# Transformer layer: causal attention, top-8 expert mixing, residuals and normalisations

A Trainium2 kernel in raw Bass, and a series of changes to it. Each change is traced through the code, then its result is given.

The kernel runs 64 attention units, one per batch and head, as eight iterations of eight units, while each engine works through its own instruction list. The attention's float32 operands are split into high and low halves; the tensor engine forms scores, transposes, value products and output projections in PSUM, `act` and `dve` copy and split them, and `pool` scales weights and probabilities. From iteration 2 on, each iteration also finishes one 128-token tile on lane 0: attention normalisation, residual, router, top-8 choice, mix and output, for tiles 0 to 5. Tile 5's closing mix and output steps on `dve` and `pool`, and tiles 6 and 7 on lanes 1 and 2, follow the last unit. Counting semaphores order the engines: most steps wait for a count derived from their unit, tile or head number.

## The inputs

The reference program's inputs, by name, type and shape:

~~~text
L0_attn_x: float32 [4, 256, 256]
L0_attn_W_Q: float32 [16, 128, 256]
L0_attn_W_K: float32 [16, 128, 256]
L0_attn_W_V: float32 [16, 128, 256]
L0_attn_W_O: float32 [16, 256, 128]
L0_ffn_router_weight: float32 [64, 256]
L0_ffn_router_bias: float32 [64]
L0_ffn_expert_bias: float32 [64, 256]
~~~

## The kernel

This version passes the check below. Parts that the changes do not touch are left out, as marked.

~~~python
from contextlib import ExitStack
import concourse.bass as bass
from concourse import mybir
F32 = mybir.dt.float32
F16 = mybir.dt.float16
ALU = mybir.AluOpType
ACT = mybir.ActivationFunctionType
AX = mybir.AxisListType.X
P = 128
B, SEQ, D = 4, 256, 256
HEADS, DH = 16, 128
EXPERTS, TOP_K = 64, 8
KD = D // P
TILES = B * SEQ // P
UNITS = B * HEADS
ITER = 8
LAST = UNITS // ITER - 1
WCOLS = 3 * D + D
QW, KW, VW, OW = 0, D, 2 * D, 3 * D
STAGE = 8
EARLY = 4
EPS = 1e-5
NEG = -1.0e9
X_SCALE = 8.0
W_SCALE = 64.0
QKV_DOWN = 0.125
QKV_SCALE = X_SCALE * W_SCALE * QKV_DOWN
P_SCALE = 16384.0
Z_DOWN = 1.0 / 16384.0
A_SCALE = QKV_SCALE * W_SCALE
S_SCALE = float(DH) ** -0.5 / QKV_SCALE ** 2
MASK = NEG / S_SCALE
HUGE = 3.0e38
STRUCK = -3.0e38
def is_int(v):
    return isinstance(v, int)
def positive(count):
    return not is_int(count) or count > 0
def in_register(eng, count):
    return count if is_int(count) else eng.to_reg(count)
def layer_kernel(nc, x, weights, router_w, router_b, expert_b, out):
    x_dram = x.rearrange("(t p) d -> p t d", p=P)
    out_dram = out.rearrange("(t p) d -> p t d", p=P)
    with ExitStack() as ctx:
        def sb(name, shape, dt):
            return ctx.enter_context(nc.sbuf_tensor(name, shape, dt))
        def pb(name, cols=512):
            return ctx.enter_context(nc.psum_tensor(name, [P, cols], F32))
        def sem(name):
            return ctx.enter_context(nc.semaphore(name))
# ... lines 51 to 101 left out
        y_n = [sb(f"y_n{i}", [P, D], F32) for i in lanes]
        qk_ps = pb("qk_ps")
        v_ps = [pb("v_ps0"), pb("v_ps1")]
        s_ps = pb("s_ps")
        pT_ps = pb("pT_ps")
        z_ps = pb("z_ps")
        o_ps = pb("o_ps")
        aux_ps = [pb("aux_ps"), v_ps[1]]
        last_o = [o_ps, v_ps[0]]
        aux_of_lane = [aux_ps[0], s_ps, aux_ps[1]]
        x_loaded = [sem(f"x_loaded{b}") for b in range(B)]
        w_loaded = [sem(f"w_loaded{h}") for h in range(HEADS)]
        small_loaded = sem("small_loaded")
        out_stored = sem("out_stored")
        consts_cleared = sem("consts_cleared")
        consts_ready = sem("consts_ready")
        attn_cleared = sem("attn_cleared")
        w_hi_by_pool = sem("w_hi_by_pool")
        vo_weights_scaled = sem("vo_weights_scaled")
        vo_weights_low = sem("vo_weights_low")
        probs_scaled = sem("probs_scaled")
        mid_ready = sem("mid_ready")
        y_normed = sem("y_normed")
# ... lines 125 to 176 left out
        def all_units(eng, unit):
            for U in (-2, -1):
                unit(U // ITER, U % ITER)
            for t in (0, 1):
                for k in range(ITER):
                    unit(t, k)
            with eng.Fori(2, LAST) as t:
                for k in range(ITER):
                    unit(t, k)
            for k in range(ITER):
                unit(LAST, k)
            unit(LAST + 1, 0)
        def exists(t, k, ahead):
            return not is_int(t) or 0 <= ITER * t + k + ahead < UNITS
        def is_last(t):
            return is_int(t) and t == LAST
        def number(t, k, ahead=0):
            return t * ITER + (k + ahead)
        def pair_number(t, k):
            return t * (ITER // 2) + k // 2
        X_TILE_AT = {2 * i - 3: i for i in range(2, TILES)}
        def stats(who, lane, src):
            nc.vector.bn_stats(norm_of[f"{who}{lane}"][0][:, :], src).then_inc(stats_of[who], 1)
        def moments(dve, who, lane, count):
            bn6, mv, _, _ = norm_of[f"{who}{lane}"]
            n = in_register(dve, count)
            dve.wait_ge(x_loaded[0], 16)
            dve.wait_ge(stats_of[who], n)
            nc.vector.bn_aggr(mv[:, :], bn6[:, :]).then_inc(moments_of[who], 1)
        def inverse_deviation(pool, who, lane, eps, scale, count):
            _, mv, var, rstd = norm_of[f"{who}{lane}"]
            n = in_register(pool, count)
            pool.wait_ge(consts_ready, 2)
            if who == "mix":
                pool.wait_ge(mix_eps_ready, n)
            pool.wait_ge(moments_of[who], n)
            nc.gpsimd.tensor_scalar(var[:, :], mv[:, 1:2], eps, scale, ALU.add, ALU.mult).then_inc(var_of[who], 1)
            pool.wait_ge(var_of[who], count)
            nc.gpsimd.tensor_tensor(rstd[:, :], var[:, :], minus_half[:, :], ALU.pow).then_inc(rstd_of[who], 1)
        def normalised(dve, who, lane, dst, src, count, done):
            _, mv, _, rstd = norm_of[f"{who}{lane}"]
            dve.wait_ge(rstd_of[who], count)
            nc.vector.tensor_scalar(dst, src, mv[:, 0:1], rstd[:, 0:1], ALU.subtract, ALU.mult).then_inc(done, 1)
        @block.sync
        def _(sp):
            sp.dma_start(x_sb[:, 0:2, :], x_dram[:, 0:2, :]).then_inc(x_loaded[0], 16)
            for h in range(HEADS):
                if h >= STAGE:
                    sp.wait_ge(qk_weights_split, h - STAGE + 1)
                    if h - STAGE < EARLY:
                        sp.wait_ge(vo_weights_split, h - STAGE + 1)
                    else:
                        sp.wait_ge(vo_weights_low, h - STAGE + 1 - EARLY)
                sp.dma_start(w_raw[:, h % STAGE, :], weights[h]).then_inc(w_loaded[h], 16)
                if 1 <= h < B:
                    sp.dma_start(x_sb[:, 2 * h:2 * h + 2, :], x_dram[:, 2 * h:2 * h + 2, :]).then_inc(x_loaded[h], 16)
                if h == B:
                    sp.dma_start(rw_sb[:, :, :], router_w).then_inc(small_loaded, 16)
                    sp.dma_start(rb_sb[:, :], router_b).then_inc(small_loaded, 16)
                    sp.dma_start(eb_sb[:, :], expert_b).then_inc(small_loaded, 16)
            with sp.Fori(0, TILES) as e:
                sp.wait_ge(out_ready, e + 1)
                sp.dma_start(out_dram[:, bass.ds(e, 1), :], out_sb[:, bass.ds(e, 1), :]).then_inc(out_stored, 16)
            sp.wait_ge(out_stored, 16 * TILES)
        @block.gpsimd
        def _(pool):
# ... lines 243 to 248 left out
            def token_rstd(i):
                inverse_deviation(pool, "x", i % 2, EPS, X_SCALE ** -2, i + 1)
# ... lines 251 to 256 left out
            nc.gpsimd.memset(averager[:, :], 1.0 / D).then_inc(consts_ready, 1)
            nc.gpsimd.memset(attn[:, :, :], 0.0).then_inc(attn_cleared, 1)
            for lane in lanes:
                nc.gpsimd.memset(chosen[lane][:, :], 0.0).then_inc(attn_cleared, 1)
            def finish(lane, e, step):
                if step == "attn rstd":
                    inverse_deviation(pool, "attn", lane, EPS * A_SCALE ** 2, 1.0, e + 1)
                if step == "residual":
                    pool.wait_ge(attn_normed, e + 1)
                    nc.gpsimd.tensor_tensor(x_mid[lane][:, :], attn_n[lane][:, :], x_sb[:, e, :],
                                            ALU.add).then_inc(mid_ready, 1)
                if step == "mid rstd":
                    inverse_deviation(pool, "mid", lane, EPS, 1.0, e + 1)
                if step == "mix rstd":
                    inverse_deviation(pool, "mix", lane, mix_eps[lane][:, 0:1], 1.0, e + 1)
                if step == "mix eps":
                    n = in_register(pool, e + 1)
                    pool.wait_ge(consts_ready, 2)
                    pool.wait_ge(expo_ready, n)
                    nc.gpsimd.tensor_scalar(mix_eps[lane][:, :], expo_sum[lane][:, :], expo_sum[lane][:, 0:1], EPS,
                                            ALU.mult, ALU.mult).then_inc(mix_eps_ready, 1)
                if step == "output":
                    _, mv, _, rstd = norm_of[f"mix{lane}"]
                    n = in_register(pool, e + 1)
                    pool.wait_ge(consts_ready, 2)
                    pool.wait_ge(rstd_of["mix"], n)
                    nc.gpsimd.tensor_scalar(mix_shift[:, :], mv[:, 0:1], rstd[:, 0:1], -1.0,
                                            ALU.mult, ALU.mult).then_inc(mix_shift_ready, 1)
                    n = in_register(pool, e + 1)
                    pool.wait_ge(consts_ready, 2)
                    pool.wait_ge(mix_shift_ready, n)
                    nc.gpsimd.tensor_scalar(y_n[lane][:, :], y_sb[lane][:, :], rstd[:, 0:1], mix_shift[:, 0:1],
                                            ALU.mult, ALU.add).then_inc(y_normed, 1)
                    pool.wait_ge(y_normed, e + 1)
                    nc.gpsimd.tensor_tensor(out_sb[:, e, :], y_n[lane][:, :], x_mid[lane][:, :],
                                            ALU.add).then_inc(out_ready, 1)
            STEPS = {1: ("attn rstd", "residual"), 2: ("mid rstd",), 6: ("mix eps",), 7: ("mix rstd", "output")}
            LAST_STEPS = {1: ("attn rstd", "residual"), 2: ("mid rstd",), 7: ("mix eps",)}
            def unit(t, k):
                U = number(t, k)
                if is_int(t) and EARLY <= U + 6 < HEADS:
                    h = U + 6
                    pool.wait_ge(w_loaded[h], 16)
                    nc.gpsimd.tensor_scalar(w_raw[:, h % STAGE, VW:WCOLS], w_raw[:, h % STAGE, VW:WCOLS], W_SCALE,
                                            1.0, ALU.mult, ALU.mult).then_inc(vo_weights_scaled, 1)
                    nc.gpsimd.tensor_scalar(w_hi[:, h, 0:VW], w_raw[:, h % STAGE, 0:VW], W_SCALE, 1.0,
                                            ALU.mult, ALU.mult).then_inc(w_hi_by_pool, 1)
                if exists(t, k, 1) and not (is_int(t) and U + 1 == UNITS - 1):
                    n = in_register(pool, U + 2)
                    pool.wait_ge(consts_ready, 2)
                    pool.wait_ge(sums_inverted, n)
                    s = (k + 1) % 2
                    nc.gpsimd.tensor_scalar(probs[:, s, 0:P], probs[:, s, 0:P], inv_sum[:, s, 0:1], P_SCALE,
                                            ALU.mult, ALU.mult)
                    nc.gpsimd.tensor_scalar(probs[:, s, P:3 * P], probs[:, s, P:3 * P], inv_sum[:, s, 1:2], P_SCALE,
                                            ALU.mult, ALU.mult).then_inc(probs_scaled, 1)
                if is_int(t) and EARLY <= U + 4 < HEADS:
                    h = U + 4
                    pool.wait_ge(vo_weights_high, h + 1 - EARLY)
                    nc.gpsimd.tensor_tensor(w_lo[:, h, VW:WCOLS], w_raw[:, h % STAGE, VW:WCOLS],
                                            w_hi[:, h, VW:WCOLS], ALU.subtract).then_inc(vo_weights_low, 1)
                if is_int(t) and U in X_TILE_AT:
                    token_rstd(X_TILE_AT[U])
                if not is_int(t) or 2 <= t <= LAST:
                    for step in (LAST_STEPS if is_last(t) else STEPS).get(k, ()):
                        finish(0, t - 2, step)
            all_units(pool, unit)
            finish(1, TILES - 2, "attn rstd")
            finish(2, TILES - 1, "attn rstd")
            finish(1, TILES - 2, "mid rstd")
            finish(2, TILES - 1, "mid rstd")
            finish(1, TILES - 2, "mix eps")
            finish(0, TILES - 3, "mix rstd")
            finish(0, TILES - 3, "output")
            finish(2, TILES - 1, "mix eps")
            finish(1, TILES - 2, "mix rstd")
            finish(2, TILES - 1, "mix rstd")
        @block.scalar
        def _(act):
            def weights_high(h, first, end):
                act.wait_ge(w_loaded[h], 16)
                nc.scalar.activation(w_hi[:, h, first:end], w_raw[:, h, first:end], ACT.Copy,
                                     scale=W_SCALE).then_inc(w_hi_by_act, 1)
            def tokens_high(i):
                act.wait_ge(x_turned, i + 1)
                nc.scalar.activation(xT_hi[:, :, i * P:(i + 1) * P],
                                     aux_ps[i == 1][:, 0:D].rearrange("p (c n) -> p c n", c=KD),
                                     ACT.Copy).then_inc(x_hi_done, 1)
            def finish(lane, e, step):
                if step == "copy mid":
                    act.wait_ge(mid_turned, e + 1)
                    nc.scalar.activation(midT[lane][:, :, :],
                                         aux_of_lane[lane][:, 0:D].rearrange("p (c n) -> p c n", c=KD),
                                         ACT.Copy).then_inc(midT_ready, 1)
                if step == "exponentials":
                    act.wait_ge(logit_max_found, e + 1)
                    nc.scalar.activation(expo[lane][:, :], logit[lane][:, :], ACT.Exp, bias=logit_nmax[lane][:, :],
                                         accum_out=expo_sum[lane][:, :]).then_inc(expo_ready, 1)
                if step == "copy chosen":
                    act.wait_ge(chosen_turned, e + 1)
                    nc.scalar.activation(chosenT[lane][:, :], aux_of_lane[lane][:, 320:320 + P],
                                         ACT.Copy).then_inc(chosenT_ready, 1)
            def unit(t, k):
                U = number(t, k)
                in_finish = not is_int(t) or 2 <= t <= LAST
                if exists(t, k, -1):
                    act.wait_ge(z_summed, U)
                    nc.scalar.activation(z_hi[:, (k + 1) % 2, :], z_ps[:, 0:SEQ], ACT.Copy,
                                         scale=Z_DOWN).then_inc(z_hi_done, 1)
                if in_finish and k == 4:
                    finish(0, t - 2, "copy mid")
                if in_finish and k == 7 and not is_last(t):
                    finish(0, t - 2, "copy chosen")
                if exists(t, k, 0):
                    act.wait_ge(probs_turned, U + 1)
                    nc.scalar.activation(pT_hi[:, k % 2, :], pT_ps[:, 0:3 * P], ACT.Copy).then_inc(pT_hi_done, 1)
                if k == 7 and is_last(t):
                    finish(0, t - 2, "copy chosen")
                if exists(t, k, 1):
                    act.wait_ge(neg_max_ready, U + 2)
                    s = (k + 1) % 2
                    nc.scalar.activation(probs[:, s, 0:P], neg_scores[:, s, 0:P], ACT.Exp, bias=neg_max[:, s, 0:1],
                                         scale=-1.0, accum_out=row_sum[:, s, 0:1])
                    nc.scalar.activation(probs[:, s, P:3 * P], neg_scores[:, s, P:3 * P], ACT.Exp,
                                         bias=neg_max[:, s, 1:2], scale=-1.0,
                                         accum_out=row_sum[:, s, 1:2]).then_inc(probs_exped, 1)
                if exists(t, k, 2):
                    act.wait_ge(qk_projected, U + 3)
                    nc.scalar.activation(qk_hi[:, k % 2, :], qk_ps[:, :], ACT.Copy,
                                         scale=QKV_DOWN).then_inc(qk_hi_done, 1)
                if in_finish and k == 5:
                    finish(0, t - 2, "exponentials")
                if is_int(t) and U - 3 in X_TILE_AT:
                    tokens_high(X_TILE_AT[U - 3])
                if k % 2 and exists(t, k, 1):
                    act.wait_ge(v_projected, pair_number(t, k) + 2)
                    nc.scalar.activation(v_hi[:, (k // 2 + 1) % 2, :, :, :],
                                         v_ps[(k // 2 + 1) % 2][:, :].rearrange("p (m h n) -> p m h n", m=2, h=2),
                                         ACT.Copy,
                                         scale=QKV_DOWN).then_inc(v_hi_done, 1)
                if is_int(t) and U < 0:
                    weights_high(U + 4, 0, VW)
                    weights_high(U + 4, VW, WCOLS)
                if is_int(t) and EARLY <= U + 5 < HEADS:
                    h = U + 5
                    act.wait_ge(vo_weights_scaled, h + 1 - EARLY)
                    nc.scalar.activation(w_hi[:, h, VW:WCOLS], w_raw[:, h % STAGE, VW:WCOLS],
                                         ACT.Copy).then_inc(vo_weights_high, 1)
# ... lines 405 to 415 left out
        def _(dve):
            def weights_low(h, first, end, high_done, count, split):
                dve.wait_ge(high_done, count)
                nc.vector.scalar_tensor_tensor(out=w_lo[:, h, first:end], in0=w_raw[:, h % STAGE, first:end],
                                               scalar=W_SCALE, in1=w_hi[:, h, first:end], op0=ALU.mult,
                                               op1=ALU.subtract).then_inc(split, 1)
            def token_moments(i):
                dve.wait_ge(x_loaded[i // 2], 16)
                stats("x", i % 2, x_sb[:, i, :])
                moments(dve, "x", i % 2, i + 1)
            def token_normalise(i):
                normalised(dve, "x", i % 2, xn[:, i % 2, :], x_sb[:, i, :], i + 1, x_normed)
            def tokens_low(i):
                dve.wait_ge(x_hi_done, i + 1)
                nc.vector.scalar_tensor_tensor(out=xT_lo[:, :, i * P:(i + 1) * P],
                                               in0=aux_ps[i == 1][:, 0:D].rearrange("p (c n) -> p c n", c=KD),
                                               scalar=1.0, in1=xT_hi[:, :, i * P:(i + 1) * P],
                                               op0=ALU.mult, op1=ALU.subtract).then_inc(x_split, 1)
            def add_attention(t):
                dve.wait_ge(o_summed, t)
                first = (t - 1) // 2 * 2
                tiles = attn[:, bass.ds(first, 2), :]
                nc.vector.tensor_tensor(tiles, o_ps[:, :].rearrange("p (a d) -> p a d", a=2), tiles,
                                        ALU.add).then_inc(attn_added, 1)
            def finish(lane, e, step):
                if step == "last head":
                    dve.wait_ge(o_summed, e + 3)
                    nc.vector.tensor_tensor(attn[:, e, :], last_o[lane - 1][:, 0:D], attn[:, e, :],
                                            ALU.add).then_inc(attn_added, 1)
                if step == "attn stats":
                    dve.wait_ge(attn_added, e + 2 if lane == 0 else e + 3)
                    stats("attn", lane, attn[:, e, :])
                if step == "attn moments":
                    moments(dve, "attn", lane, e + 1)
                if step == "norm attn":
                    normalised(dve, "attn", lane, attn_n[lane][:, :], attn[:, e, :], e + 1, attn_normed)
                if step == "mid stats":
                    dve.wait_ge(mid_ready, e + 1)
                    stats("mid", lane, x_mid[lane][:, :])
                if step == "mid moments":
                    moments(dve, "mid", lane, e + 1)
                if step == "norm mid":
                    normalised(dve, "mid", lane, h_sb[lane][:, :], x_mid[lane][:, :], e + 1, h_ready)
                if step == "logits":
# ... lines 460 to 462 left out
                    nc.vector.scalar_tensor_tensor(out=logit[lane][:, :], in0=aux_of_lane[lane][:, D:D + EXPERTS],
                                                   scalar=rstd[:, 0:1], in1=rb_sb[:, :], op0=ALU.mult,
                                                   op1=ALU.add).then_inc(logit_biased, 1)
                if step == "negate max":
                    dve.wait_ge(logit_biased, e + 1)
                    nc.vector.tensor_reduce(logit_nmax[lane][:, :], logit[lane][:, :], AX, ALU.max,
                                            negate=True).then_inc(logit_max_found, 1)
                if step == "top":
                    n = in_register(dve, e + 1)
                    dve.wait_ge(x_loaded[0], 16)
                    dve.wait_ge(logit_biased, n)
                    nc.vector.max(top[lane][:, :], logit[lane][:, :]).then_inc(top_found, 1)
                if step == "strike":
                    n = in_register(dve, e + 1)
# ... lines 477 to 480 left out
                if step == "choose":
                    dve.wait_ge(expo_ready, e + 1)
                    dve.wait_ge(top_struck, e + 1)
                    nc.vector.scalar_tensor_tensor(out=chosen[lane][:, 0:EXPERTS], in0=struck[lane][:, :],
                                                   scalar=STRUCK / 2, in1=expo[lane][:, :], op0=ALU.is_lt,
                                                   op1=ALU.mult).then_inc(chosen_ready, 1)
                if step == "sum top":
                    dve.wait_ge(chosen_ready, e + 1)
                    nc.vector.reduce_sum(top_sum[lane][:, :], chosen[lane][:, 0:EXPERTS],
                                         AX).then_inc(top_summed, 1)
                if step == "mix":
                    dve.wait_ge(mix_ready, e + 1)
                    dve.wait_ge(top_summed, e + 1)
                    nc.vector.scalar_tensor_tensor(out=y_sb[lane][:, :], in0=h_sb[lane][:, :],
                                                   scalar=top_sum[lane][:, 0:1], in1=aux_of_lane[lane][:, 0:D],
                                                   op0=ALU.mult, op1=ALU.add).then_inc(y_ready, 1)
                if step == "mix stats":
                    dve.wait_ge(y_ready, e + 1)
# ... lines 499 to 501 left out
                if step == "residual":
                    dve.wait_ge(attn_normed, e + 1)
                    nc.vector.tensor_tensor(x_mid[lane][:, :], attn_n[lane][:, :], x_sb[:, e, :],
                                            ALU.add).then_inc(mid_ready, 1)
                if step == "norm mix":
                    normalised(dve, "mix", lane, y_n[lane][:, :], y_sb[lane][:, :], e + 1, y_normed)
                if step == "output":
                    dve.wait_ge(y_normed, e + 1)
                    nc.vector.tensor_tensor(out_sb[:, e, :], y_n[lane][:, :], x_mid[lane][:, :],
                                            ALU.add).then_inc(out_ready, 1)
            def centre_router():
                dve.wait_ge(small_loaded, 16 * 3)
                dve.wait_ge(router_averaged, 1)
                for c in range(KD):
                    nc.vector.tensor_tensor(rw_mid[:, c, :], rw_sb[:, c, :], aux_ps[0][:, D:D + EXPERTS],
                                            ALU.subtract).then_inc(router_centred, 1)
            def v_low(G, slot):
                dve.wait_ge(v_hi_done, G + 1)
                nc.vector.scalar_tensor_tensor(out=v_lo[:, slot, :, :, :].rearrange("p m h n -> p (m h n)"),
                                               in0=v_ps[slot][:, :], scalar=QKV_DOWN,
                                               in1=v_hi[:, slot, :, :, :].rearrange("p m h n -> p (m h n)"),
                                               op0=ALU.mult, op1=ALU.subtract).then_inc(v_split, 1)
            STEPS = {1: ("attn stats", "attn moments"), 3: ("norm mid",), 5: ("logits", "negate max"),
                     6: ("choose", "sum top"), 7: ("mix",)}
            STEPS_AT_END = {1: ("norm attn",), 2: ("mid stats", "mid moments"), 5: ("top", "strike"),
                            7: ("mix stats", "mix moments")}
            LAST_STEPS = {1: ("attn stats", "attn moments"), 3: ("norm mid",), 5: ("logits", "negate max")}
            LAST_STEPS_AT_END = {1: ("norm attn",), 2: ("mid stats", "mid moments"), 5: ("top", "strike"),
                                 6: ("choose", "sum top")}
            def unit(t, k):
                U = number(t, k)
                in_finish = not is_int(t) or 2 <= t <= LAST
                if exists(t, k, -1):
                    dve.wait_ge(z_hi_done, U)
                    nc.vector.scalar_tensor_tensor(out=z_lo[:, (k + 1) % 2, :], in0=z_ps[:, 0:SEQ], scalar=Z_DOWN,
                                                   in1=z_hi[:, (k + 1) % 2, :], op0=ALU.mult,
                                                   op1=ALU.subtract).then_inc(z_split, 1)
                if exists(t, k, 1):
                    s = (k + 1) % 2
                    n = in_register(dve, U + 2)
# ... lines 542 to 548 left out
                if exists(t, k, 0):
                    dve.wait_ge(pT_hi_done, U + 1)
                    nc.vector.scalar_tensor_tensor(out=pT_lo[:, k % 2, :], in0=pT_ps[:, 0:3 * P], scalar=1.0,
                                                   in1=pT_hi[:, k % 2, :], op0=ALU.mult,
                                                   op1=ALU.subtract).then_inc(pT_split, 1)
                if is_int(t) and U - 2 in X_TILE_AT:
                    token_normalise(X_TILE_AT[U - 2])
                if k % 2 == 0 and exists(t, k, 0):
                    v_low(pair_number(t, k), k // 2 % 2)
                if is_int(t) and 4 <= U + 4 < HEADS:
                    weights_low(U + 4, 0, VW, w_hi_by_pool, U + 1, qk_weights_split)
                if in_finish:
                    for step in (LAST_STEPS if is_last(t) else STEPS).get(k, ()):
                        finish(0, t - 2, step)
                if exists(t, k, 1):
                    dve.wait_ge(probs_exped, U + 2)
                    nc.vector.reciprocal(inv_sum[:, s, :], row_sum[:, s, :]).then_inc(sums_inverted, 1)
                    if is_int(t) and U + 1 == UNITS - 1:
                        dve.wait_ge(sums_inverted, U + 2)
                        nc.vector.tensor_scalar(probs[:, s, 0:P], probs[:, s, 0:P], inv_sum[:, s, 0:1], P_SCALE,
                                                ALU.mult, ALU.mult)
                        nc.vector.tensor_scalar(probs[:, s, P:3 * P], probs[:, s, P:3 * P], inv_sum[:, s, 1:2],
                                                P_SCALE, ALU.mult, ALU.mult).then_inc(probs_scaled, 1)
                if exists(t, k, 2):
                    dve.wait_ge(qk_hi_done, U + 3)
                    nc.vector.scalar_tensor_tensor(out=qk_lo[:, k % 2, :], in0=qk_ps[:, :], scalar=QKV_DOWN,
                                                   in1=qk_hi[:, k % 2, :], op0=ALU.mult,
                                                   op1=ALU.subtract).then_inc(qk_split, 1)
                if is_int(t) and U < 0:
                    weights_low(U + 4, 0, VW, w_hi_by_act, 2 * U + 9, qk_weights_split)
                    weights_low(U + 4, VW, WCOLS, w_hi_by_act, 2 * U + 10, vo_weights_split)
                if is_int(t):
                    if U - 3 in X_TILE_AT:
                        tokens_low(X_TILE_AT[U - 3])
                    if U in X_TILE_AT:
                        token_moments(X_TILE_AT[U])
                if is_int(t) and U == HEADS - 1:
                    centre_router()
                if k == 7 and is_last(t):
                    add_attention(t + 1)
                if k == 0 and not (is_int(t) and (t < 1 or t > LAST)):
                    if is_int(t) and t == 1:
                        dve.wait_ge(attn_cleared, 1 + len(lanes))
                    add_attention(t)
                if in_finish:
                    for step in (LAST_STEPS_AT_END if is_last(t) else STEPS_AT_END).get(k, ()):
                        finish(0, t - 2, step)
            token_moments(0)
            token_moments(1)
            token_normalise(0)
            weights_low(0, 0, VW, w_hi_by_act, 1, qk_weights_split)
            token_normalise(1)
            weights_low(1, 0, VW, w_hi_by_act, 2, qk_weights_split)
            tokens_low(0)
            tokens_low(1)
            weights_low(0, VW, WCOLS, w_hi_by_act, 3, vo_weights_split)
            weights_low(1, VW, WCOLS, w_hi_by_act, 4, vo_weights_split)
            all_units(dve, unit)
            for lane, step in ((1, "last head"), (1, "attn stats"), (2, "last head"), (1, "attn moments"),
                               (2, "attn stats"), (2, "attn moments"), (1, "norm attn"), (1, "residual"),
                               (2, "norm attn"), (1, "mid stats"), (2, "residual"), (1, "mid moments"),
                               (2, "mid stats"), (2, "mid moments"), (0, "mix"), (0, "mix stats"), (1, "logits"),
                               (0, "mix moments"), (1, "negate max"), (1, "top"),
                               (2, "logits"), (1, "strike"), (2, "negate max"), (1, "norm mid"), (2, "top"),
                               (1, "choose"), (2, "strike"), (1, "sum top"), (2, "choose"), (2, "norm mid"),
                               (2, "sum top"), (1, "mix"), (1, "mix stats"), (2, "mix"), (1, "mix moments"),
                               (2, "mix stats"), (2, "mix moments"), (1, "norm mix"), (1, "output"),
                               (2, "norm mix"), (2, "output")):
                finish(lane, TILES - 3 + lane, step)
        @block.tensor
        def _(pe):
            SPLIT = ((0, 0), (0, 1), (1, 0))
            SPLIT_CHUNKS = [(0, j, c) for c in range(KD) for j in (0, 1)] + [(1, 0, c) for c in range(KD)]
            w = (w_hi, w_lo)
            xT = (xT_hi, xT_lo)
            qk = (qk_hi, qk_lo)
            v = (v_hi, v_lo)
            pT = (pT_hi, pT_lo)
            z = (z_hi, z_lo)
            def place(t, k, ahead, half, batch, next_half, next_batch):
                if is_int(t):
                    return (ITER * t + k + ahead) % HEADS, (ITER * t + k + ahead) // HEADS
                if k + ahead < 0:
                    return next_half * ITER + (k + ahead + ITER), None
                if k + ahead < ITER:
                    return half * ITER + (k + ahead), batch
                return next_half * ITER + (k + ahead - ITER), next_batch
            def tokens_turn(i):
                pe.wait_ge(x_normed, i + 1)
                for c in range(KD):
                    last = nc.tensor.transpose(aux_ps[i == 1][:, c * P:(c + 1) * P], xn[:, i % 2, c * P:(c + 1) * P],
                                               ident[:, :])
                last.then_inc(x_turned, 1)
            def finish(lane, e, step):
                if step == "turn mid":
                    pe.wait_ge(mid_ready, e + 1)
                    for c in range(KD):
                        last = nc.tensor.transpose(aux_of_lane[lane][:, c * P:(c + 1) * P],
                                                   x_mid[lane][:, c * P:(c + 1) * P], ident[:, :])
                    last.then_inc(mid_turned, 1)
                if step == "route":
                    pe.wait_ge(midT_ready, e + 1)
                    for c in range(KD):
                        last = nc.tensor.matmul(aux_of_lane[lane][:, D:D + EXPERTS], midT[lane][:, c, :],
                                                rw_mid[:, c, :],
                                                start=(c == 0), stop=(c == KD - 1))
                    last.then_inc(logits_ready, 1)
                if step == "turn chosen":
                    pe.wait_ge(chosen_ready, e + 1)
                    nc.tensor.transpose(aux_of_lane[lane][:, 320:320 + P], chosen[lane][:, :],
                                        ident[:, :]).then_inc(chosen_turned, 1)
                if step == "mix":
                    pe.wait_ge(chosenT_ready, e + 1)
                    nc.tensor.matmul(aux_of_lane[lane][:, 0:D], chosenT[lane][0:EXPERTS, :], eb_sb[:, :],
                                     start=True, stop=True).then_inc(mix_ready, 1)
            STEPS = {3: ("turn mid",), 4: ("route",), 6: ("turn chosen",)}
            LAST_STEPS = {3: ("turn mid",), 4: ("route",)}
            def unit(t, k):
                U = number(t, k)
                if is_int(t):
                    half = batch = next_half = next_batch = None
                else:
                    half, batch, next_half, next_batch = regs
                where = (half, batch, next_half, next_batch)
                if exists(t, k, 1):
                    pe.wait_ge(qk_split, U + 2)
                    if positive(U + 1):
# ... lines 676 to 680 left out
                    for n, (i, j) in enumerate(SPLIT):
                        last = nc.tensor.matmul(s_ps[:, P:3 * P], qk[i][:, s, P:2 * P], qk[j][:, s, SEQ:2 * SEQ],
                                                start=(n == 0), stop=(n == 2))
                    last.then_inc(scores_ready, 1)
                if exists(t, k, 0):
                    pe.wait_ge(probs_scaled, U + 1)
                    if positive(U):
                        pe.wait_ge(pT_split, U)
                    for n in range(3):
                        last = nc.tensor.transpose(pT_ps[:, n * P:(n + 1) * P], probs[:, k % 2, n * P:(n + 1) * P],
                                                   ident[:, :])
                    last.then_inc(probs_turned, 1)
                if not is_int(t) or 2 <= t <= LAST:
                    if k == 7:
                        finish(0, t - 2, "turn chosen" if is_last(t) else "mix")
                if exists(t, k, 2):
# ... lines 697 to 701 left out
                    for part, base in ((0, QW), (1, KW)):
                        for n, (i, j, c) in enumerate(SPLIT_CHUNKS):
                            last = nc.tensor.matmul(qk_ps[:, part * SEQ:(part + 1) * SEQ],
                                                    w[i][:, h, base + c * P:base + (c + 1) * P],
                                                    xT[j][:, c, cols], start=(n == 0), stop=(n == 5))
                    last.then_inc(qk_projected, 1)
                if exists(t, k, -1):
                    pe.wait_ge(z_split, U)
                    if k == 1 and positive(t):
                        pe.wait_ge(attn_added, t)
                    ends = is_int(t) and t > LAST
                    if ends:
                        pe.wait_ge(attn_added, t)
                    h, _ = place(t, k, -1, *where)
                    s = (k + 1) % 2
                    for a in range(2):
# ... lines 718 to 722 left out
                        if ends:
                            last.then_inc(o_summed, 1)
                    if (k == 0 and not ends) or (k == 7 and is_last(t)):
                        last.then_inc(o_summed, 1)
                if exists(t, k, 2 - k % 2):
                    h, b = place(t, k, 2 - k % 2, *where)
# ... lines 729 to 741 left out
                    if a == 1:
                        last.then_inc(v_projected, 1)
                if is_int(t) and U - 2 in X_TILE_AT:
                    tokens_turn(X_TILE_AT[U - 2])
                if is_int(t) and U == HEADS - 1:
                    pe.wait_ge(x_split, TILES)
                    pe.wait_ge(consts_ready, 4)
                    pe.wait_ge(small_loaded, 16 * 3)
                    for c in range(KD):
                        last = nc.tensor.matmul(aux_ps[0][:, D:D + EXPERTS], averager[:, :], rw_sb[:, c, :],
                                                start=(c == 0), stop=(c == KD - 1))
                    last.then_inc(router_averaged, 1)
                if not is_int(t) or 2 <= t <= LAST:
                    for step in (LAST_STEPS if is_last(t) else STEPS).get(k, ()):
                        finish(0, t - 2, step)
                if exists(t, k, 0):
                    pe.wait_ge(pT_split, U + 1)
                    pe.wait_ge(v_split, pair_number(t, k) + 1)
                    g, hh, s = k // 2 % 2, k % 2, k % 2
                    for n, (i, j) in enumerate(SPLIT):
                        nc.tensor.matmul(z_ps[:, 0:SEQ], v[i][:, g, 0, hh, :], pT[j][:, s, 0:SEQ],
                                         start=(n == 0), stop=False, skip_group_check=True)
                    for n, (i, j) in enumerate(SPLIT):
                        last = nc.tensor.matmul(z_ps[:, P:SEQ], v[i][:, g, 1, hh, :], pT[j][:, s, SEQ:3 * P],
                                                start=False, stop=(n == 2), skip_group_check=True)
                    last.then_inc(z_summed, 1)
                if k == 7 and is_last(t):
                    finish(0, t - 2, "mix")
            pe.wait_ge(consts_ready, 2)
            tokens_turn(0)
            tokens_turn(1)
            regs = None
            for U in (-2, -1):
                unit(-1, U % ITER)
            for t in (0, 1):
                for k in range(ITER):
                    unit(t, k)
            with pe.Fori(2, LAST) as t:
                regs = (pe.snap(t % 2), pe.snap(t // 2), pe.snap((t + 1) % 2), pe.snap((t + 1) // 2))
                for k in range(ITER):
# ... lines 782 to 788 left out
def kernel(**inputs):
# ... lines 790 to 793 left out
    def head_rows(w):
        w = _np.asarray(w).transpose(0, 2, 1).reshape(HEADS, KD, P, DH)
        return w.transpose(0, 2, 1, 3).reshape(HEADS, P, KD * DH)
# ... lines 797 to 806 left out
    for name, a in (("x", x), ("weights", weights), ("router_w", router_w), ("router_b", router_b),
                    ("expert_b", expert_b)):
        arrays[f"in_{name}_dram"] = a
        args.append(nc.dram_tensor(f"in_{name}_dram", a.shape, F32, kind="ExternalInput").ap())
    args.append(nc.dram_tensor("out_0_dram", (B * SEQ, D), F32, kind="ExternalOutput").ap())
# ... lines 812 to 815 left out
~~~

## The check

Each version is built for the chip and then run in the instruction-level simulator with its race detector on. The run must end, and the outputs must be finite and agree with the reference within bounds. A version can fail by a data race (a PSUM bank conflict among them), a semaphore race, a deadlock, NaN or inf, wrong values, a read of memory that it has not written, or a refusal by the build. The simulator fills memory that was never written with NaN and refuses most reads of bytes that still belong to an earlier tile.

## Change 1, to the kernel above

This one passes the check and is taken as given; a later change starts from it.

~~~diff
--- before.py
+++ after.py
@@ -108,7 +108,7 @@
         o_ps = pb("o_ps")
         aux_ps = [pb("aux_ps"), v_ps[1]]
         last_o = [o_ps, v_ps[0]]
-        aux_of_lane = [aux_ps[0], s_ps, aux_ps[1]]
+        aux_of_lane = [aux_ps[0], aux_ps[0], aux_ps[1]]
         x_loaded = [sem(f"x_loaded{b}") for b in range(B)]
         w_loaded = [sem(f"w_loaded{h}") for h in range(HEADS)]
         small_loaded = sem("small_loaded")
@@ -301,7 +301,7 @@
                                             1.0, ALU.mult, ALU.mult).then_inc(vo_weights_scaled, 1)
                     nc.gpsimd.tensor_scalar(w_hi[:, h, 0:VW], w_raw[:, h % STAGE, 0:VW], W_SCALE, 1.0,
                                             ALU.mult, ALU.mult).then_inc(w_hi_by_pool, 1)
-                if exists(t, k, 1) and not (is_int(t) and U + 1 == UNITS - 1):
+                if exists(t, k, 1):
                     n = in_register(pool, U + 2)
                     pool.wait_ge(consts_ready, 2)
                     pool.wait_ge(sums_inverted, n)
@@ -321,16 +321,15 @@
                     for step in (LAST_STEPS if is_last(t) else STEPS).get(k, ()):
                         finish(0, t - 2, step)
             all_units(pool, unit)
+            finish(0, TILES - 3, "mix rstd")
             finish(1, TILES - 2, "attn rstd")
             finish(2, TILES - 1, "attn rstd")
             finish(1, TILES - 2, "mid rstd")
             finish(2, TILES - 1, "mid rstd")
-            finish(1, TILES - 2, "mix eps")
-            finish(0, TILES - 3, "mix rstd")
             finish(0, TILES - 3, "output")
-            finish(2, TILES - 1, "mix eps")
-            finish(1, TILES - 2, "mix rstd")
-            finish(2, TILES - 1, "mix rstd")
+            for step in ("mix eps", "mix rstd"):
+                for lane in (1, 2):
+                    finish(lane, TILES - 3 + lane, step)
         @block.scalar
         def _(act):
             def weights_high(h, first, end):
@@ -437,11 +436,12 @@
                 tiles = attn[:, bass.ds(first, 2), :]
                 nc.vector.tensor_tensor(tiles, o_ps[:, :].rearrange("p (a d) -> p a d", a=2), tiles,
                                         ALU.add).then_inc(attn_added, 1)
+            def add_last_head():
+                for a in range(2):
+                    dve.wait_ge(o_summed, LAST + 2 + a)
+                    nc.vector.tensor_tensor(attn[:, TILES - 2 + a, :], last_o[a][:, 0:D], attn[:, TILES - 2 + a, :],
+                                            ALU.add).then_inc(attn_added, 1)
             def finish(lane, e, step):
-                if step == "last head":
-                    dve.wait_ge(o_summed, e + 3)
-                    nc.vector.tensor_tensor(attn[:, e, :], last_o[lane - 1][:, 0:D], attn[:, e, :],
-                                            ALU.add).then_inc(attn_added, 1)
                 if step == "attn stats":
                     dve.wait_ge(attn_added, e + 2 if lane == 0 else e + 3)
                     stats("attn", lane, attn[:, e, :])
@@ -527,7 +527,7 @@
                             7: ("mix stats", "mix moments")}
             LAST_STEPS = {1: ("attn stats", "attn moments"), 3: ("norm mid",), 5: ("logits", "negate max")}
             LAST_STEPS_AT_END = {1: ("norm attn",), 2: ("mid stats", "mid moments"), 5: ("top", "strike"),
-                                 6: ("choose", "sum top")}
+                                 6: ("choose", "sum top"), 7: ("mix",)}
             def unit(t, k):
                 U = number(t, k)
                 in_finish = not is_int(t) or 2 <= t <= LAST
@@ -563,12 +563,6 @@
                 if exists(t, k, 1):
                     dve.wait_ge(probs_exped, U + 2)
                     nc.vector.reciprocal(inv_sum[:, s, :], row_sum[:, s, :]).then_inc(sums_inverted, 1)
-                    if is_int(t) and U + 1 == UNITS - 1:
-                        dve.wait_ge(sums_inverted, U + 2)
-                        nc.vector.tensor_scalar(probs[:, s, 0:P], probs[:, s, 0:P], inv_sum[:, s, 0:1], P_SCALE,
-                                                ALU.mult, ALU.mult)
-                        nc.vector.tensor_scalar(probs[:, s, P:3 * P], probs[:, s, P:3 * P], inv_sum[:, s, 1:2],
-                                                P_SCALE, ALU.mult, ALU.mult).then_inc(probs_scaled, 1)
                 if exists(t, k, 2):
                     dve.wait_ge(qk_hi_done, U + 3)
                     nc.vector.scalar_tensor_tensor(out=qk_lo[:, k % 2, :], in0=qk_ps[:, :], scalar=QKV_DOWN,
@@ -586,7 +580,11 @@
                     centre_router()
                 if k == 7 and is_last(t):
                     add_attention(t + 1)
-                if k == 0 and not (is_int(t) and (t < 1 or t > LAST)):
+                if is_int(t) and t > LAST:
+                    finish(0, TILES - 3, "mix stats")
+                    finish(0, TILES - 3, "mix moments")
+                    add_last_head()
+                elif k == 0 and not (is_int(t) and t < 1):
                     if is_int(t) and t == 1:
                         dve.wait_ge(attn_cleared, 1 + len(lanes))
                     add_attention(t)
@@ -604,17 +602,11 @@
             weights_low(0, VW, WCOLS, w_hi_by_act, 3, vo_weights_split)
             weights_low(1, VW, WCOLS, w_hi_by_act, 4, vo_weights_split)
             all_units(dve, unit)
-            for lane, step in ((1, "last head"), (1, "attn stats"), (2, "last head"), (1, "attn moments"),
-                               (2, "attn stats"), (2, "attn moments"), (1, "norm attn"), (1, "residual"),
-                               (2, "norm attn"), (1, "mid stats"), (2, "residual"), (1, "mid moments"),
-                               (2, "mid stats"), (2, "mid moments"), (0, "mix"), (0, "mix stats"), (1, "logits"),
-                               (0, "mix moments"), (1, "negate max"), (1, "top"),
-                               (2, "logits"), (1, "strike"), (2, "negate max"), (1, "norm mid"), (2, "top"),
-                               (1, "choose"), (2, "strike"), (1, "sum top"), (2, "choose"), (2, "norm mid"),
-                               (2, "sum top"), (1, "mix"), (1, "mix stats"), (2, "mix"), (1, "mix moments"),
-                               (2, "mix stats"), (2, "mix moments"), (1, "norm mix"), (1, "output"),
-                               (2, "norm mix"), (2, "output")):
-                finish(lane, TILES - 3 + lane, step)
+            for step in ("attn stats", "attn moments", "norm attn", "residual", "mid stats", "mid moments", "logits",
+                         "negate max", "norm mid", "top", "strike", "choose", "sum top", "mix", "mix stats",
+                         "mix moments", "norm mix", "output"):
+                for lane in (1, 2):
+                    finish(lane, TILES - 3 + lane, step)
         @block.tensor
         def _(pe):
             SPLIT = ((0, 0), (0, 1), (1, 0))
~~~

## Change 2, on top of change 1

~~~diff
--- before.py
+++ after.py
@@ -654,7 +654,7 @@
                     nc.tensor.matmul(aux_of_lane[lane][:, 0:D], chosenT[lane][0:EXPERTS, :], eb_sb[:, :],
                                      start=True, stop=True).then_inc(mix_ready, 1)
             STEPS = {3: ("turn mid",), 4: ("route",), 6: ("turn chosen",)}
-            LAST_STEPS = {3: ("turn mid",), 4: ("route",)}
+            LAST_STEPS = {3: ("turn mid",), 4: ("route",), 7: ("mix",)}
             def unit(t, k):
                 U = number(t, k)
                 if is_int(t):
@@ -757,8 +757,6 @@
                         last = nc.tensor.matmul(z_ps[:, P:SEQ], v[i][:, g, 1, hh, :], pT[j][:, s, SEQ:3 * P],
                                                 start=False, stop=(n == 2), skip_group_check=True)
                     last.then_inc(z_summed, 1)
-                if k == 7 and is_last(t):
-                    finish(0, t - 2, "mix")
             pe.wait_ge(consts_ready, 2)
             tokens_turn(0)
             tokens_turn(1)
~~~

The change moves lane 0's "mix" matmul in the last iteration from the end of `unit` on the tensor engine into `LAST_STEPS`, ahead of the `z_ps` matmuls. Two things are to be checked: whether `chosenT_ready` can reach its count without that unit's `z_summed`, and whether every earlier access to `aux_ps[0]` has finished when the matmul writes it.

The moved matmul waits for `chosenT_ready` at 6. In `act`'s `unit(7, 7)` the steps are `act.wait_ge(z_summed, U)` with U = 63, the `pT_hi` copy after `probs_turned` 64, then "copy chosen" after `chosen_turned` 6. The 63rd `z_summed` comes from the tensor engine's `unit(7, 6)`. Its `unit(7, 7)` issues the `probs` transposes and "turn chosen" ahead of `LAST_STEPS`. The 64th `z_summed` is first awaited in `unit(8, 0)`, so the wait is met without it.

On `aux_ps[0]`, tile 5's "copy mid" raises `midT_ready` to 6, which "route" awaits. `dve` reads the logits and raises `logit_biased`; "negate max", "exponentials" and "choose" follow by `logit_biased`, `logit_max_found` and `expo_ready`, and "turn chosen" waits for `chosen_ready` 6. "copy chosen" then reads columns 320 to 447 and raises `chosenT_ready`. Tile 4's "mix" read precedes all of this, since "mix stats" waited for `y_ready` 5 on `dve`. Every reader of the bank has therefore finished when the matmul writes columns 0 to 255.

Verdict: it passes the check.

Result: the version passed the check.

## Change 3, on top of change 2

~~~diff
--- before.py
+++ after.py
@@ -326,10 +326,12 @@
             finish(2, TILES - 1, "attn rstd")
             finish(1, TILES - 2, "mid rstd")
             finish(2, TILES - 1, "mid rstd")
+            finish(1, TILES - 2, "mix eps")
+            finish(0, TILES - 3, "mix rstd")
             finish(0, TILES - 3, "output")
-            for step in ("mix eps", "mix rstd"):
-                for lane in (1, 2):
-                    finish(lane, TILES - 3 + lane, step)
+            finish(2, TILES - 1, "mix eps")
+            finish(1, TILES - 2, "mix rstd")
+            finish(2, TILES - 1, "mix rstd")
         @block.scalar
         def _(act):
             def weights_high(h, first, end):
~~~

The change replaces the closing `pool` loop over "mix eps" and "mix rstd" with explicit `finish` calls placed around lane 0's "output". Two things are to be checked: whether lane 1's "mix eps" can pass its `expo_ready` wait ahead of lane 0's "output", and whether `var_of["mix"]` and `rstd_of["mix"]` rise once per token tile, so that each wait identifies its own lane's result.

Lane 1's "mix eps" waits for `expo_ready` at 7, raised by "exponentials" after `logit_max_found` 7. `dve` raises that in "negate max"; the steps before it take attn and mid rstd from `pool`, both issued above. Lane 0's "output" raises only `mix_shift_ready`, `y_normed` and `out_ready`, which no `dve` step up to "negate max" awaits. The first place holds.

`finish(0, TILES - 3, "mix rstd")` already stands right after `all_units(pool, unit)`, and the diff adds the same call below. Tiles 0 to 4 raise `var_of["mix"]` to 5 and the kept call raises it to 6. The added call writes `var` of `mix0` again and then executes `pool.wait_ge(var_of[who], count)` with 6, already met. The `ALU.pow` instruction therefore reads `var` with no wait on the write just before it.

Both writes compute the same value, so a stale read there would not change the numbers. The second fault could: the repeat lifts `rstd_of["mix"]` to 7, releasing `dve`'s lane 1 "norm mix" before lane 1's `rstd` exists. It comes later, because that increment follows the unordered read.

Verdict: it fails with a data race.

Result: the version failed with a data race.

~~~text
RaceCondition: Single-core race (core 0)
READ(var_mix0) without proper synchronization with prior op WRITE(var_mix0) which is Pool instruction #268, but this READ is only synchronized with Pool instructions through #266.
Prior Instruction I-473 :  PL TensorScalarPtr wait:S[moments_mix]>=6 out=[dt.float32@var_mix0_set:[[1, 128], [1, 1]]] in=[dt.float32@mv_mix0_set+1:[[2, 128], [1, 1]], dt.float32@mix_eps0_set:[[1, 128], [1, 1]], 1] op0=AluOpType.add reverse0=False op1=AluOpType.mult reverse1=False apply_transpose=False is_tensor_scalar_addr=False is_scalar_tensor_tensor=False is_tensor_tensor_scan=False negate_second_output=False  update:S[var_mix_ready]++1
[cut]
~~~

## Change 4, on top of change 2

~~~diff
--- before.py
+++ after.py
@@ -326,10 +326,12 @@
             finish(2, TILES - 1, "attn rstd")
             finish(1, TILES - 2, "mid rstd")
             finish(2, TILES - 1, "mid rstd")
+            finish(1, TILES - 2, "mix eps")
+            finish(0, TILES - 3, "mix rstd")
             finish(0, TILES - 3, "output")
-            for step in ("mix eps", "mix rstd"):
-                for lane in (1, 2):
-                    finish(lane, TILES - 3 + lane, step)
+            finish(2, TILES - 1, "mix eps")
+            finish(1, TILES - 2, "mix rstd")
+            finish(2, TILES - 1, "mix rstd")
         @block.scalar
         def _(act):
             def weights_high(h, first, end):
@@ -602,11 +604,17 @@
             weights_low(0, VW, WCOLS, w_hi_by_act, 3, vo_weights_split)
             weights_low(1, VW, WCOLS, w_hi_by_act, 4, vo_weights_split)
             all_units(dve, unit)
-            for step in ("attn stats", "attn moments", "norm attn", "residual", "mid stats", "mid moments", "logits",
-                         "negate max", "norm mid", "top", "strike", "choose", "sum top", "mix", "mix stats",
-                         "mix moments", "norm mix", "output"):
-                for lane in (1, 2):
-                    finish(lane, TILES - 3 + lane, step)
+            for lane, step in ((1, "last head"), (1, "attn stats"), (2, "last head"), (1, "attn moments"),
+                               (2, "attn stats"), (2, "attn moments"), (1, "norm attn"), (1, "residual"),
+                               (2, "norm attn"), (1, "mid stats"), (2, "residual"), (1, "mid moments"),
+                               (2, "mid stats"), (2, "mid moments"), (0, "mix"), (0, "mix stats"), (1, "logits"),
+                               (0, "mix moments"), (1, "negate max"), (1, "top"),
+                               (2, "logits"), (1, "strike"), (2, "negate max"), (1, "norm mid"), (2, "top"),
+                               (1, "choose"), (2, "strike"), (1, "sum top"), (2, "choose"), (2, "norm mid"),
+                               (2, "sum top"), (1, "mix"), (1, "mix stats"), (2, "mix"), (1, "mix moments"),
+                               (2, "mix stats"), (2, "mix moments"), (1, "norm mix"), (1, "output"),
+                               (2, "norm mix"), (2, "output")):
+                finish(lane, TILES - 3 + lane, step)
         @block.tensor
         def _(pe):
             SPLIT = ((0, 0), (0, 1), (1, 0))
~~~

The change rewrites the closing sequences on `pool` and `dve` as explicit lists that interleave lanes 0, 1 and 2. Two things are to be checked: whether each lane's steps run once across `unit` and the lists, keeping `y_ready`, `moments_of["mix"]` and `rstd_of["mix"]` in step with the tiles, and whether `aux_ps[0]` holds lane 0's mix whenever "mix" reads it for that lane.

In the version it starts from, `LAST_STEPS_AT_END` issues lane 0's "mix" in `unit(7, 7)`, and `unit(8, 0)` issues its "mix stats" and "mix moments" and calls `add_last_head()`. The list repeats all three steps; its "last head" entries match no branch and emit nothing. `y_ready` and `moments_of["mix"]` reach 7 with six tiles mixed. On `pool`, lane 0's "mix rstd" also stands twice.

`aux_of_lane[1]` is `aux_ps[0]`. The list's (1, "residual") raises `mid_ready` to 7, which releases lane 1's "turn mid" into columns 0 to 255 and, after `act`'s copy, "route" into 256 to 319. The repeated (0, "mix") waits for `mix_ready` 6 and `top_summed` 6, both met in `unit(7, 7)`, and (1, "logits"), which consumes the route, comes after it. Nothing orders its read behind the route matmuls in that bank. The Trainium skill's PSUM page says such a pair collides even at disjoint columns. The mix could also read lane 1's transposes.

`pool`'s repeat is met later: it follows a wait for `expo_ready` 7, which needs `dve`'s (1, "negate max"), listed after (0, "mix").

Verdict: it fails with a data race.

Result: the version failed with a data race.

~~~text
PsumBankConflict: PSUM bank conflict (core 0): DVE READ(aux_ps) and the earlier PE WRITE(aux_ps) both use PSUM bank 7, partitions 0-31, and nothing orders them: the earlier instruction is PE instruction #2556 and engine DVE is only synchronized with PE instructions through #2550. Two engines may not access one 2048-byte PSUM bank within the same 32-partition quadrant at the same time, reads included and whether or not their bytes overlap (here partitions 0-127 on PE and 0-127 on DVE): the bank is one single-ported RAM per partition and the hardware does not arbitrate. On trn2 the NEFF runs to completion and NRT reports TRAINIUM_NC_ERROR_TYPE_PSUM_COLLISION (NRT_EXEC_COMPLETED_WITH_ERR, code 1004), a colliding read can return corrupted data and a colliding Activation or DVE write is mostly dropped; measured for every pairing of a PE write, an Activation read or write and a DVE read or write in one block, clean across quadrants and across banks. Order the two with a semaphore wait, or put them on different banks. (neuron-cc's scheduler fences such pairs, in a pass concourse does not run; Tile serializes the accesses to each PSUM bank.)
[cut]
~~~
